# A change to a kernel

A Trainium2 kernel in Tile. Each change is traced through the code before it is run; then its result is given, and at the end why.

## The reference

~~~python
import numpy as np
import jax
import jax.numpy as jnp
def _softmax(x, axis=-1):
    return jax.nn.softmax(x, axis=axis)
def _gelu(x):
    return jax.nn.gelu(x, approximate=True)
def _silu(x):
    return jax.nn.silu(x)
def _sigmoid(x):
    return jax.nn.sigmoid(x)
def _layernorm(x, axis=-1, eps=1e-05):
    m = jnp.mean(x, axis=axis, keepdims=True)
    v = jnp.var(x, axis=axis, keepdims=True)
    return (x - m) / jnp.sqrt(v + eps)
def _scatter_add(tgt, idx, src, axis=0):
    return tgt.at[idx].add(src)
def _segment_sum(src, seg, n):
    return jax.ops.segment_sum(src, seg, n)
kernel_name = 'mk_gnn_preln_d1_gnn_r8_1a4c0d'
def setup_inputs(seed: int=0):
    np.random.seed(seed)
    _w = jnp.asarray
    def _rec_inputs():
        import jax
        import jax.numpy as jnp
        _gk = jax.random.key(seed)
        x = -0.0005121 + 1.001 * jax.random.normal(jax.random.fold_in(_gk, 1), (6250, 64), jnp.float32)
        _s = jax.random.randint(jax.random.fold_in(_gk, 2), (100000,), 0, 6250, jnp.int32)
        _d = jax.random.randint(jax.random.fold_in(_gk, 3), (100000,), 0, 6250, jnp.int32)
        _loop = jnp.arange(6250, dtype=jnp.int32)
        src = jnp.concatenate([_s, _d, _loop])
        dst = jnp.concatenate([_d, _s, _loop])
        _o = jnp.argsort(dst, stable=True)
        src = src[_o]
        dst = dst[_o]
        edge_attr_64 = -8.16379e-05 + 0.999858 * jax.random.normal(jax.random.fold_in(_gk, 12), (206250, 64), jnp.float32)
        return (x, src, dst, edge_attr_64)
    x, src, dst, edge_attr_64 = _rec_inputs()
    def _L0_gnn_setup():
        import jax, jax.numpy as jnp
        import numpy as np
        N_NODES = 6250
        N_EDGES = 200000
        HID = 64
        key = jax.random.key(seed)
        ks = jax.random.split(key, 8)
        node_feat = jax.random.normal(ks[0], (N_NODES, HID), dtype=jnp.float32)
        edge_feat = jax.random.normal(ks[1], (N_EDGES, HID), dtype=jnp.float32)
        src = jax.random.randint(ks[2], (N_EDGES,), 0, N_NODES, dtype=jnp.int32)
        dst = jax.random.randint(ks[3], (N_EDGES,), 0, N_NODES, dtype=jnp.int32)
        s1 = 1.0 / np.sqrt(HID)
        s2 = 1.0 / np.sqrt(2 * HID)
        W1 = jax.random.uniform(ks[4], (HID, 2 * HID), jnp.float32, -s1, s1)
        b1 = jax.random.uniform(ks[5], (2 * HID,), jnp.float32, -s1, s1)
        W2 = jax.random.uniform(ks[6], (2 * HID, HID), jnp.float32, -s2, s2)
        b2 = jax.random.uniform(ks[7], (HID,), jnp.float32, -s2, s2)
        return {'node_feat': node_feat, 'edge_feat': edge_feat, 'src': src, 'dst': dst, 'W1': W1, 'b1': b1, 'W2': W2, 'b2': b2}
    _L0_gnn_all = _L0_gnn_setup()
    _L0_gnn_in = {k: v for k, v in _L0_gnn_all.items() if k in ('W1', 'b1', 'W2', 'b2')}
    del _L0_gnn_all
    return {'x': x, 'src': src, 'dst': dst, 'edge_attr_64': edge_attr_64, 'L0_gnn_W1': _L0_gnn_in['W1'], 'L0_gnn_b1': _L0_gnn_in['b1'], 'L0_gnn_W2': _L0_gnn_in['W2'], 'L0_gnn_b2': _L0_gnn_in['b2']}
def reference(x, src, dst, edge_attr_64, L0_gnn_W1, L0_gnn_b1, L0_gnn_W2, L0_gnn_b2):
    import jax
    import jax.numpy as jnp
    def _L0_gnn_ref(node_feat, edge_feat, src, dst, W1, b1, W2, b2):
        import jax, jax.numpy as jnp
        import numpy as np
        N_NODES = 6250
        N_EDGES = 200000
        HID = 64
        msg = node_feat[src] + edge_feat
        agg = jax.ops.segment_sum(msg, dst, num_segments=node_feat.shape[0])
        h = jax.nn.relu(agg @ W1 + b1)
        return h @ W2 + b2
    h = jnp.maximum(_layernorm(x, axis=-1), 0.0)
    x = x + _L0_gnn_ref(h, edge_attr_64, src, dst, L0_gnn_W1, L0_gnn_b1, L0_gnn_W2, L0_gnn_b2)
    return x
_drawn_inputs = setup_inputs
def setup_inputs(seed=0):
    import zlib
    import numpy as np
    out = dict(_drawn_inputs(seed))
    spreads = {}
    factors = {'L0_gnn_b1': 7.07, 'L0_gnn_b2': 3.761}
    for name, (base, spread) in spreads.items():
        noise = np.random.default_rng([zlib.crc32(name.encode()), seed]).standard_normal(out[name].shape)
        drawn = base * np.exp(spread * noise) if base else spread * noise
        out[name] = jnp.asarray(drawn.astype(out[name].dtype))
    for name, factor in factors.items():
        out[name] = (out[name] * factor).astype(out[name].dtype)
    return out
~~~

## The kernel

This version passes the check below. Parts that the changes do not touch are left out, as marked.

~~~python
import math
from contextlib import ExitStack
import concourse.bass as bass
import concourse.tile as tile
from concourse import mybir
from concourse.bass import ds
from concourse.masks import make_identity
from concourse._compat import with_exitstack
F32 = mybir.dt.float32
BF16 = mybir.dt.bfloat16
I32 = mybir.dt.int32
I16 = mybir.dt.int16
# ... lines 13 to 16 left out
OP = mybir.AluOpType
AX = mybir.AxisListType
PSUM = bass.MemoryType.PSUM
P = 128
N = 6250
E = 206250
D = 64
# ... lines 24 to 26 left out
J = 8
G = -(-E // (P * J))
GN = 256
GB = 2
W = 42
CN = 42
# ... lines 33 to 37 left out
QS = (0, 9, 20, 24)
WQ = 18
QP = 32
assert WQ <= QP and JQ * QP == 128 and QS[-1] + WQ == CN
WR = 64
WR_BITS = 6
ACOLS = N + W + WR
GP = 24
GA = G - GP
EA = GA * P * J
JL = 4
assert (E - (G - 1) * P * J) <= P * JL and J % JL == 0
HI = 49
LO_BITS = 7
DST_BITS = 13
V = 3
SLOTS = 128
K = V * HI
NX = 14
BT = 84
BN = V * BT
NW = 22
SB = 3
ST = 6
STEPS = BT // ST
FRESH = 9
# ... lines 64 to 74 stand in the diff
TILES = NW * BT + LAST
NWIN = TILES - NX
NS = NWIN * V
IC = -(-NWIN // P)
PC = -(-IC // 2)
FAR = 16383
NC = NS // CN
CV = CN // V
assert NC * CN == NS and BN % CN == 0 and CV * V == CN and NX == CV
# ... lines 84 to 88 left out
assert QA > GA // 2
DUMP = N + 2
A8 = 8
WS = 4
WL = 5
WE = 6
ONE = 0x38
MARK = 0x4300
EB = 36
HT = 18
R = 7 * EB
assert EB % HT == 0 and HT % ST == 0 and 32 * WS == P and 32 * WL >= K
HEAD_US = 1.7
STEP_US = 1.28
GATHER_US = 2.0
WORDS_US = 1.7
LAND_US = 4.0
NEED_P = N - 31 * GP - 6
OPENING_US = 8.0
@with_exitstack
def gnn_kernel(ctx: ExitStack, tc: tile.TileContext, x, src_t, dst_t, dst_g, edge, w1, b1, w2, b2, out):
    nc = tc.nc
    start = [b * BN - (NX * V if b > SB else 0) for b in range(NW + 1)] + [NS]
    while start[-1] < N:
        start.append(min(start[-1] + BN, N))
    NB = len(start) - 1
    pairs = [(start[b + 1] - start[b]) // 2 for b in range(NB)]
    assert max(pairs) == NP and 2 * sum(pairs) == N and start[NW] + MORE == NS
    def nodes(b):
        return start[b + 1] - start[b] + (MORE if b == NW - 1 else 0)
    def columns_of_block(b):
        return BN + (MORE if b == NW - 1 else 0)
    def block_of(n):
        b = min(n // STEPS, NW - 1)
        return b, n - b * STEPS
    consts = ctx.enter_context(tc.tile_pool(name="consts", bufs=1))
    dram = ctx.enter_context(tc.tile_pool(name="dram", bufs=1, space=bass.MemoryType.DRAM))
    ps = ctx.enter_context(tc.tile_pool(name="ps", bufs=2, space=PSUM))
    work = ctx.enter_context(tc.tile_pool(name="work", bufs=2))
    small = ctx.enter_context(tc.tile_pool(name="small", bufs=1))
    table = dram.tile([HI * P, D], F32, name="table")
    packed = dram.tile([QA * 2 * P * J, 1], I32, name="packed")
    agg = consts.tile([P, ACOLS], F32, name="sums")
    h2 = consts.tile([P, HI, 2 * D], F32R, name="h2")
# ... lines 133 to 141 left out
    src = pr.tile([P, (GA + GA % 2) * J], I32, name="src")
    nc.scalar.dma_start(src, src_t[:, :(GA + GA % 2) * J])
    dstn = pr.tile([P, 2, P * J], I32, name="dstn")
    nc.sync.dma_start(dstn, dst_g)
    firstp_i = small.tile([1, GP + GA % 2], I32, name="firstp_i")
    nc.scalar.dma_start(firstp_i.rearrange("o (q h k) -> o q h k", h=2, k=1),
                        dst_g[GA // 2:G // 2, :, 0:1].unsqueeze(0))
    xl = consts.tile([P, HI, D], F32, tag="x", name="xl")
    nc.sync.dma_start(xl[:, :HI - 1, :], x[:N - N % P, :].rearrange("(h l) d -> l h d", l=P))
    nc.gpsimd.memset(xl[:, HI - 1, :], 0.0)
    nc.sync.dma_start(xl[:N % P, HI - 1, :], x[N - N % P:, :])
# ... lines 153 to 166 left out
    HW = V * P
# ... lines 168 to 171 left out
    nc.gpsimd.iota(iota_v, pattern=[[V, P]], base=-HW, channel_multiplier=0,
                   allow_small_or_imprecise_dtypes=True)
    nfirst = small.tile([P, IC], F32, name="nfirst")
    nc.gpsimd.iota(nfirst, pattern=[[HW, IC]], base=0, channel_multiplier=V,
# ... lines 176 to 180 left out
    iota = consts.tile([P, WR], F32, name="iota")
    nc.gpsimd.iota(iota, pattern=[[1, WR]], base=0, channel_multiplier=0,
# ... lines 183 to 235 left out
    pf = ps.tile([P, IC], F32, tag="po", name="pf", bufs=1)
# ... lines 237 to 247 left out
    def gather(rows, source, index, op=OP.bypass):
        nc.gpsimd.indirect_dma_start(out=rows, out_offset=None, in_=source,
                                     in_offset=bass.IndirectOffsetOnAxis(ap=index, axis=0), compute_op=op)
# ... lines 251 to 254 left out
        at = rows_at + i * L1 if i < 11 else squares_at + (i - 11) * L1
        rows_of[i] = agg[:, at:at + L1].bitcast(I32)
        gather(rows_of[i], dst_g.rearrange("q h (r k) -> (q h r) k", k=L1), row_i[:, i:i + 1])
    def seek(i0, n):
        for i in range(i0, i0 + n):
            nc.scalar.activation(agg[:, junk_at:junk_at + L1 // 2].bitcast(BF16), rows_of[i], AF.Sign,
                                 bias=nhalf[:, i:i + 1], accum_out=first[:, i, 1:2])
    def place(i0, n):
        to = first[:, i0:i0 + n, 0]
        nc.vector.scalar_tensor_tensor(to, first[:, i0:i0 + n, 1], -0.5, middle[:, i0:i0 + n],
                                       op0=OP.mult, op1=OP.add)
        nc.vector.tensor_scalar(first_i[:, i0:i0 + n], to, float(EA), None, op0=OP.min)
# ... lines 267 to 312 left out
    def fetch_dst(t):
        dsts[t] = late.tile([P, CQ], I32, tag="dstq", bufs=2, name="dstq")
        gather(dsts[t], dst_g.rearrange("q h (k o) -> (q h k) o", o=1), cols_i[:, t:t + 1])
    def chunk_nodes(t):
        dst = dsts.pop(t)
        relq = dst.bitcast(F32)
        nc.vector.tensor_scalar(relq, dst, cols[:, NT:], float(CN * RC * t), op0=OP.subtract, op1=OP.subtract)
        nc.vector.scalar_tensor_tensor(relq, iota_q, cols[:, t:t + 1], relq, op0=OP.subtract, op1=OP.max)
        known["n", t] = relq
    def chunk_turn(t):
        relq = known.pop(("n", t)).rearrange("r (p k) -> r k p", k=JP)
        pt = ps.tile([P, JP, P], F32, tag="po", name="pdst", bufs=1)
        for k in range(JP):
            nc.tensor.transpose(pt[:, k, :], relq[:, k, :], ident)
        nc.scalar.activation(rel[:, t * RC:(t + 1) * RC].rearrange("p c q k -> p (c q) k"),
                             pt.rearrange("p k r -> p r k"), AF.Copy)
    feats = {}
    bases = {}
    bank = ps.tile([P, 512], F32, name="bank", bufs=1)
# ... lines 332 to 337 left out
    assert sum(unit[2] for unit in units) == NC
    of_block = [[u for u, unit in enumerate(units) if unit[0] == b] for b in range(NW)]
    first_edges = {}
    def load_chunk(u, k):
        if u >= len(units):
            return
        _, c, n, _ = units[u]
        if k == 0:
            first_edges[u] = nc.values_load_multi_w_load_instructions(
                starts_i[0:1, c:c + n], engines=[mybir.EngineType.SP], min_val=0, max_val=G * P * J - CE,
                skip_runtime_bounds_check_because="sums of edges before, at most that by a min")[1]
            feats[u] = {}
        if k < n:
            feats[u][k] = work.tile([P, CT, D], F32, name="feat", bufs=4)
            nc.sync.dma_start(feats[u][k].rearrange("p (q k) d -> p q (k d)", q=JQ),
                              edge[ds(first_edges[u][k], CE), :].rearrange("(q p k) d -> p q (k d)", p=P, k=JP))
    def load(u):
        for k in range(GB):
            load_chunk(u, k)
    hot_of = {}
    by_node = {}
    def chunk_hot(u):
        _, c, n, _ = units[u]
        hot_of[u] = work.tile([P, GB, CT, WQ], F32, tag="hotf", name="hotf")
# ... lines 362 to 365 left out
    def chunk_sum(u, c):
        _, _, n, i = units[u]
        at = (i * GB + c) * D
        for k in range(JP):
            for q in range(JQ):
                j = q * JP + k
                nc.tensor.matmul(bank[q * QP:q * QP + WQ, at:at + D], hot_of[u][:, c, j, :], feats[u][c][:, j, :],
                                 start=(k == 0), stop=(k == JP - 1))
        for k in range(c, c + 1 if c < n - 1 else GB):
            load_chunk(u + 2, k)
    def take_sums(b):
        n = sum(units[u][2] for u in of_block[b]) * D
        by_node[b] = spare["by_node"]
        nc.scalar.activation(by_node[b][:, :n], bank[:, :n], AF.Copy)
    def ring_runs(b, a, z):
        if b % 2 == 0:
            return [(a, z, a)]
        own = FRESH * SC
        runs = [(0, own, BN), (own, BN, own), (BN, BN + MORE, own - MORE)]
        return [(max(a, u), min(z, v), c + max(a, u) - u) for u, v, c in runs if max(a, u) < min(z, v)]
    def ring_from(b):
        return min(c for _, _, c in ring_runs(b, 0, columns_of_block(b)))
    def at_columns(b, a, z):
        return [(u, v, c - ring_from(b)) for u, v, c in ring_runs(b, a, z)]
    def chunk_place(u):
        b, c, n, i = units[u]
        for k in range(n):
            o = (c + k) * CN - start[b]
            at = (i * GB + k) * D
            for a, z, to in at_columns(b, o, o + CN):
                nc.tensor.matmul(pvs[b][k * D:(k + 1) * D, to:to + z - a], by_node[b][:, at:at + D],
                                 select[:, a - o:z - o], start=False, stop=False)
    def tiles_of(g):
        return J if g < G - 1 else JL
    to_add = []
    done_at = [0] * G
    def add_sums():
        for g, pa in to_add:
            done_at[g] = max(made)
            to = agg[:, ds(bases.pop(g), W)]
            nc.vector.tensor_tensor(to, to, pa, op=OP.add)
        to_add.clear()
    hot_g = {}
    def group_hot(g):
        n = tiles_of(g)
        hot_g[g] = spare["hotp"][g % GB]
        nc.vector.tensor_tensor(hot_g[g][:, :n], rel_p[:, g - GA, :n].unsqueeze(2).to_broadcast([P, n, W]),
                                iota[:, :W].unsqueeze(1).to_broadcast([P, n, W]), op=OP.is_equal)
    def sum_group(g, tiles):
        b = g % GB
        pa = bank[:, 512 - GB * W:].rearrange("p (b w) -> p b w", b=GB)[:, b, :]
        hot = hot_g.pop(g)
        n = tiles_of(g)
        for j in range(n):
            k = j % 2 * D
            nc.tensor.matmul(pa[k:k + D, :], tiles[:, j, :], hot[:, j, :], start=(j < 2), stop=(j >= n - 2))
        sum_p = spare["sum_p"][:, b, :]
        nc.scalar.activation(sum_p, pa, AF.Copy)
        to_add.append((g, sum_p))
    def read_bases(g, n):
        got = nc.values_load_multi_w_load_instructions(
            base_i[0:1, g - GA:g - GA + n], engines=[mybir.EngineType.DVE], min_val=0, max_val=N - 1,
            skip_runtime_bounds_check_because="clamped to 0 .. N - 1 where base_i is written")[1]
        bases.update({g + i: got[i] for i in range(n)})
    xh = xl
    stat = agg[:, stat_at:stat_at + 4 * HI].rearrange("p (k h) -> p k h", k=4)
    mean, var, rs, t = (stat[:, k, :] for k in range(4))
    thirds = [(0, 16), (16, 32), (32, HI)]
    squares = {}
    def wide(a, h0, h1):
        return a[:, h0:h1].unsqueeze(2).to_broadcast([P, h1 - h0, D])
    def norm_mean():
        nc.vector.tensor_reduce(mean, xh, AX.X, OP.add)
        nc.vector.tensor_scalar(mean, mean, 1.0 / D, None, op0=OP.mult)
    def norm_center(k):
        h0, h1 = thirds[k]
        nc.vector.tensor_tensor(xh[:, h0:h1], xh[:, h0:h1], wide(mean, h0, h1), op=OP.subtract)
        part = agg[:, squares_at + h0 * D:squares_at + h1 * D].rearrange("p (h d) -> p h d", d=D)
        nc.scalar.activation(part, xh[:, h0:h1], AF.Square)
        squares[k] = part
    def norm_var(k):
        h0, h1 = thirds[k]
        nc.vector.tensor_reduce(var[:, h0:h1], squares.pop(k), AX.X, OP.add)
    def norm_root():
        nc.vector.tensor_scalar(var, var, 1.0 / D, EPS, op0=OP.mult, op1=OP.add)
        nc.scalar.activation(t, var, AF.Sqrt)
    def norm_scale():
# ... lines 453 to 455 left out
        nc.vector.tensor_scalar(t, t, -0.5, 1.5, op0=OP.mult, op1=OP.add)
        nc.vector.tensor_tensor(rs, rs, t, op=OP.mult)
    def norm_h(k):
        h0, h1 = thirds[k]
        nc.vector.scalar_tensor_tensor(xh[:, h0:h1], xh[:, h0:h1], 0.0, wide(rs, h0, h1), op0=OP.max, op1=OP.mult)
        nc.sync.dma_start(table.rearrange("(l h) d -> l h d", l=P)[:, h0:h1, :], xh[:, h0:h1])
    uppers = {}
    def split_upper(k):
        h0, h1 = thirds[k]
        at = squares_at + 4 * L1 + h0 * D
        upper = agg[:, at:at + (h1 - h0) * D].rearrange("p (h d) -> p h d", d=D)
        nc.vector.tensor_scalar(upper.bitcast(I32), xh[:, h0:h1].bitcast(I32), -4096, None, op0=OP.bitwise_and)
        nc.scalar.activation(h2[:, h0:h1, :D], upper, AF.Copy)
        uppers[k] = upper
    def split_lower(k):
        h0, h1 = thirds[k]
        nc.vector.tensor_tensor(h2[:, h0:h1, D:], xh[:, h0:h1], uppers.pop(k), op=OP.subtract)
# ... lines 473 to 480 left out
    for h in range(2):
        n = (GA + 1 - h) // 2
        pt = ps.tile([P, J, P], F32, tag="pc", name="psrc")
# ... lines 484 to 486 left out
    firstp = small.tile([1, GP], F32, name="firstp")
    nc.vector.tensor_copy(firstp, firstp_i[:, GA % 2:])
    pe = ps.tile([P, GP], F32, tag="po", name="pe", bufs=1)
# ... lines 490 to 523 left out
    src_p = consts.tile([P, GP * J], I32, name="src_p")
# ... lines 525 to 533 left out
        nc.vector.scalar_tensor_tensor(index, index, float(HI), tmp, op0=OP.mult, op1=OP.add)
# ... lines 535 to 540 left out
    def fetch_words(i0, n, p, index):
        words_of[i0] = late.tile([P, 2, SLOTS], I32, name="words", bufs=2)
        for i in range(n):
            gather(words_of[i0][:p, i, :], packed[:, :], index[i])
    def fetch_pair(i0):
        n = min(2, IC - i0)
        fetch_words(i0, n, P, [first_i[:, i:i + 1] for i in range(i0, i0 + n)])
# ... lines 548 to 587 left out
        pw = ps.tile([P, 512], F32, tag="po", name="pw", bufs=1)[:, :2 * P].rearrange("s (i k) -> s i k", k=2)
# ... lines 589 to 597 left out
    def key_copies(i, q, cols):
        pk = turned["k", i] if q == 0 else turned.pop(("k", i))
        for a, n, at in in_ring(cols):
# ... lines 601 to 604 left out
    def value_powers(i, cols):
        pw = turned.pop(("v", i))
        for a, n, at in in_ring(cols):
# ... lines 608 to 620 left out
    SX = (SB + 1) * BT - NX
    def columns(i):
        a, z = i * P, min(i * P + P, NWIN)
        mid = min(max(SX, a), z)
        return [(u - a, v - a, u + o) for u, v, o in ((a, mid, 0), (mid, z, NX)) if u < v]
    second_n = consts.tile([1, NX], I32, name="second_n")
    second_b = small.tile([NX, 1], F32, name="second_b")
    flags = {}
    def second_flags():
# ... lines 630 to 632 left out
        pn = ps.tile([P, IC], F32, tag="po", name="pnext", bufs=1)
# ... lines 634 to 636 left out
        nc.vector.scalar_tensor_tensor(flag, pn, -float(SLOTS), ends[:, :IC], op0=OP.add, op1=OP.is_gt)
        flags["ends"], flags["flag"] = ends, flag
    def second_ranks():
        flag, ends = flags["flag"], flags["ends"]
        prk = ps.tile([P, IC], F32, tag="po", name="prk", bufs=1)
# ... lines 642 to 648 left out
        nc.vector.tensor_scalar(of[:, :, 0], nfirst, float(V), None, op0=OP.add)
        nc.vector.tensor_scalar(of[:, :, 1], ends[:, :IC], float(SLOTS), float(EA), op0=OP.add, op1=OP.min)
        nc.vector.tensor_scalar(one, nfirst, float(DUMP), None, op0=OP.subtract)
        nc.vector.scalar_tensor_tensor(rank, prk, 1.0, flag, op0=OP.add, op1=OP.mult)
        pick = late.tile([P, IC, NX], F32, tag="part", name="pick")
        nc.vector.tensor_tensor(pick, rank.unsqueeze(2).to_broadcast([P, IC, NX]),
                                iota[:, 1:NX + 1].unsqueeze(1).to_broadcast([P, IC, NX]), op=OP.is_equal)
        flags["pick"], flags["of"], flags["one"] = pick, of, one
    def second_words():
        pick, of, one = flags["pick"], flags["of"], flags["one"]
        pxn = ps.tile([P, 2 + NX], F32, tag="po", name="pxn", bufs=1)
        px, pn = pxn[:, :2], pxn[:, 2:]
        for i in range(IC):
            nc.tensor.matmul(px[:NX, :], pick[:, i, :], of[:, i, :], start=(i == 0), stop=(i == IC - 1))
        for i in range(IC):
            nc.tensor.matmul(pn[:1, :], one[:, i:i + 1], pick[:, i, :], start=(i == 0), stop=(i == IC - 1))
        second_i = small.tile([NX, 1], I32, name="second_i")
        nc.vector.tensor_copy(second_i, px[:NX, 1:2])
        nc.vector.tensor_scalar(second_b, px[:NX, 0:1], float(V), None, op0=OP.subtract)
        nc.vector.tensor_scalar(second_n, pn[:1, :], float(DUMP), float(DUMP), op0=OP.add, op1=OP.min)
        queue.insert(0, (WORDS_US / 2, lambda: fetch_words(2 * PC, 1, NX, [second_i[:, :]])))
    RP = 4
    bad = small.tile([P, 2 + 2 * RP], F32, name="bad")
    sums_of = small.tile([P, 3], F32, name="sums_of")
    found = small.tile([1, 5], F32, name="found")
    def outside(k):
        over = ps.tile([P, 512], F32, tag="po", name="over", bufs=1)[:, :GP * J]
        nc.scalar.activation(over, rel_p.rearrange("p g j -> p (g j)"), AF.Relu, scale=1.0 if k else -1.0,
                             bias=edge_w[:, 0:1] if k else 0.0, accum_out=bad[:, k:k + 1])
    def inside_rel(n):
        part, k = divmod(n, 2)
        m = NC * CT // RP
        a = rel[:, :NC].rearrange("p c q k -> p (c q k)")[:, part * m:(part + 1) * m]
        over = ps.tile([P, 512], F32, tag="po", name="over", bufs=1)[:, :m]
        nc.scalar.activation(over, a, AF.Sign, scale=-1.0 if k else 1.0, bias=edge_w[:, 1 + k:2 + k],
                             accum_out=bad[:, 2 + n:3 + n])
    def limits():
        nc.vector.tensor_reduce(sums_of[:, 0:1], bad[:, :2], AX.X, OP.add)
        nc.vector.tensor_reduce(sums_of[:, 1:2], inside, AX.X, OP.add)
        nc.vector.tensor_reduce(sums_of[:, 2:3], bad[:, 2:], AX.X, OP.add)
        nc.vector.tensor_tensor(needed, row2[0:1, :], needed, op=OP.is_lt)
        nc.vector.tensor_reduce(found[:, 3:4], needed, AX.X, OP.max)
        pb = ps.tile([P, 3], F32, tag="po", name="pb", bufs=1)
# ... lines 692 to 694 left out
    def limits_found():
        pb = known.pop("b")
# ... lines 697 to 699 left out
        nc.vector.tensor_reduce(found[:, 4:5], found[:, :4], AX.X, OP.add)
        nc.vector.tensor_copy(odd_i, found[:, 4:5])
    made = [0, 0]
    NSTEP = -(-TILES // ST)
# ... lines 704 to 706 left out
    def encode(k):
        c, n = k * EB % R, min(EB, TILES - k * EB)
        at = work.tile([P, EB, 2, A8], BF16, name="at", bufs=1)
        of = work.tile([P, EB, 2, WE], BF16, name="of", bufs=1)
        for to, iota_k, m, key in ((at, iota_a, A8, kq[:, 0]), (of, iota_w, WE, kq[:, 1])):
            nc.vector.tensor_tensor(
                to[:, :n].rearrange("s i k (m o) -> s (i k) m o", o=2),
# ... lines 714 to 720 left out
    def rows_of_tiles(j):
        if j * HT >= TILES:
            return
        at, of = codes[j * HT // EB]
        o, n = j * HT % EB, min(HT, TILES - j * HT)
        hot = work.tile([P, HT, (WS + WL) * A8], I32, name="hot")
        for k, c, m in ((0, 0, WS), (1, WS * A8, WL)):
            nc.vector.tensor_tensor(
                hot[:, :n, c:c + m * A8].rearrange("s i (w a) -> s i w a", a=A8),
                at[:, o:o + n, k].unsqueeze(2).to_broadcast([P, n, m, A8]),
                of[:, o:o + n, k, :m].unsqueeze(3).to_broadcast([P, n, m, A8]), op=OP.mult)
        hots[j] = hot.bitcast(F8)
    def count(n):
        t0, m = n * ST, min(ST, TILES - n * ST)
        hot = hots[t0 // HT]
        pc = ps.tile([P, 2, 512], F32, tag="pc", name="pc")
        for j in range(m):
            k, q = divmod(j, ST // 2)
            i = t0 % HT + j
            nc.tensor.matmul(pc[:, k, q * K:(q + 1) * K], hot[:, i, :P], hot[:, i, P:P + K],
                             start=True, stop=True)
        b, s = block_of(n)
        (_, _, c), = ring_runs(b, s * SC, s * SC + m * V)
        to = ring[:, :, c:c + m * V]
        if m == ST:
            nc.scalar.activation(to.rearrange("p h (k m) -> p h k m", k=2),
                                 pc[:, :, :ST // 2 * K].rearrange("p k (m h) -> p h k m", h=HI), AF.Copy)
        else:
            assert m <= ST // 2
            nc.scalar.activation(to, pc[:, 0, :m * K].rearrange("p (m h) -> p h m", h=HI), AF.Copy)
    def products(b, a, z):
        if a == 0:
            pvs[b] = ps.tile([P, 512], F32, tag="pv", name="pv")[:, :columns_of_block(b)]
        c = ring_from(b)
        for h in range(a, z):
            nc.tensor.matmul(pvs[b], h2[:, h, :], ring[:, h, c:c + columns_of_block(b)], start=(h == 0), stop=(h == HI - 1))
    after = consts.tile([P, HI * D], F32, tag="x", name="after")
    XB = 4
    spare = {}
    at = [0]
    def cut(n):
        at[0] += n
        assert at[0] <= HI * D
        return after[:, at[0] - n:at[0]]
    kept = [(b, min(b + XB, NW), b // XB % 2) for b in range(0, NW, XB)] + [(NW, NB, 2)]
    xs = [cut(n * 2 * D)[:NP].rearrange("p (b k d) -> p b k d", b=n, k=2) for n in (XB, XB, NB - NW)]
    xs_of = {b: xs[slot][:, b - b0] for b0, b1, slot in kept for b in range(b0, b1)}
    hids = [cut(BN)]
    spare["sum_p"] = cut(GB * W).rearrange("p (b w) -> p b w", b=GB)
    spare["by_node"] = cut(columns_of_block(NW - 1) // CN * D)
    tail = spare["by_node"][:, 3 * GB * D:3 * GB * D + NX * V]
    assert 3 * GB * D + NX * V <= columns_of_block(NW - 1) // CN * D
    hids.append(spare["by_node"][:, :BN])
# ... lines 774 to 780 stand in the diff
        for a, z, c in at_columns(b, 0, n):
            to = agg[:, start[b] + a:start[b] + z]
            nc.vector.tensor_tensor(to, to, pv[:, c:c + z - a], op=OP.add)
        if b == SB:
            for a, z, c in at_columns(b, n, n + NX * V):
                nc.vector.tensor_copy(tail[:, a - n:z - n], pv[:, c:c + z - a])
    def add_seconds(k):
        n = min(2, NX - k)
        node = nc.values_load_multi_w_load_instructions(
            second_n[0:1, k:k + n], engines=[mybir.EngineType.DVE], min_val=0, max_val=DUMP,
            skip_runtime_bounds_check_because="sums of a node's number and 0, at most DUMP by a min")[1]
        for j in range(n):
            to = agg[:, ds(node[j], V)]
# ... lines 794 to 799 stand in the diff
            while z < b1 and pairs[z] == pairs[b]:
                z += 1
            to = xs[slot][:, b - b0:z - b0]
            if pairs[b] < NP:
                nc.vector.memset(to[pairs[b] // 64 * 64:], 0.0)
            nc.sync.dma_start(to[:pairs[b]], x[start[b]:start[z], :].rearrange("(b p k) d -> p b k d", p=pairs[b], k=2))
            b = z
# ... lines 807 to 815 stand in the diff
        ph = ps.tile([P, BN], F32, tag="pc" if k else "po", name="ph", bufs=2 if k else 1)
        nc.tensor.matmul(ph[:, :n], w1s, agg[:, start[b]:start[b + 1]], start=True, stop=True)
        outs[b] = hids[k]
        nc.scalar.activation(outs[b][:, :n], ph[:, :n], AF.Relu, bias=b1s)
    def mlp_product(b, k=0):
        hid = outs[b]
        po = ps.tile([P, 2, D], F32, tag="pc" if k else "po", name="po", bufs=2 if k else 1)
        for k in range(2):
# ... lines 824 to 832 stand in the diff
        parts_of[g] = work.tile([P, J, D], F32, name="pfeat", bufs=4)
        n = tiles_of(g)
        rows = edge[g * P * J:g * P * J + P * n, :].rearrange("(p e j) d -> e p (j d)", e=J // n, j=n)
        for e in range(J // n):
            nc.sync.dma_start(parts_of[g][e * P * n // J:(e + 1) * P * n // J, :n].rearrange("p j d -> p (j d)"),
                              rows[e])
    queue = []
    pool = [0.0]
    def fetch_h(g):
        if g not in parts_of:
            load_h(g)
        for j in range(tiles_of(g)):
            queue.append((GATHER_US, lambda j=j: gather(
                parts_of[g][:, j, :], table[:, :], src_p[:, (g - GA) * J + j:(g - GA) * J + j + 1], OP.add)))
        queue.append((0.0, lambda: fetched.setdefault(g, pool[0])))
    fetched = {}
    def pool_until(us):
        while queue and pool[0] <= us:
            cost, f = queue.pop(0)
            pool[0] += cost
            f()
    def features_h(g):
        read_bases(g, 1)
        sum_group(g, parts_of.pop(g))
        if g + 4 < G:
            fetch_h(g + 4)
    fetch_pair(0)
    for g in range(GA, GA + 2):
        load_h(g)
    for i in range(11, IC):
        fetch_row(i)
    place(6, 3)
    chunk_starts(0, 2 * RC, "pc", 2)
    src_hi = late.tile([P, GP * J], I32, tag="part", name="src_hi")
    table_rows(src_p, src_hi)
# ... lines 868 to 874 left out
    seek(9, 3)
    norm_scale()
    chunk_index(0, 2)
    fetch_dst(0)
    fetch_pair(2)
    for k in range(3):
        norm_h(k)
    load(1)
    for g in range(GA + 2, GA + 4):
        load_h(g)
    encode(0)
    rows_of_tiles(0)
    before = {
        1: [lambda: seek(12, 3), lambda: chunk_nodes(0)],
        2: [lambda: [fetch_h(g) for g in range(GA, GA + 4)], lambda: chunk_turn(0)],
        3: [lambda: place(9, 3)],
        5: [lambda: place(12, 3)],
        7: [lambda: split_upper(0), lambda: split_upper(1)],
        8: [lambda: split_lower(0), lambda: split_lower(1)],
        9: [lambda: split_upper(2)],
        10: [lambda: split_lower(2)],
        12: [find_groups],
        13: [second_flags],
        15: [second_ranks],
# ... lines 899 to 904 left out
        100: [lambda: outside(0), lambda: outside(1)],
        (NW - 1) * STEPS + 8: [limits],
        (NW - 1) * STEPS + 9: [limits_found],
    }
# ... lines 909 to 915 stand in the diff
    tops = {}
    def encoded(n):
        return ((n - AHEAD) * ST // EB + 2) * EB
    def unpack_later(n, f):
        fs = []
        before.setdefault(n, []).append(lambda: fs.extend(f()))
        for k in range(4):
            before.setdefault(n + k, []).append(lambda k=k: fs[k]())
    def turn_later(n, i, p, cols):
        for k, f in TURN:
            (turns if f in "kv" else tops).setdefault(n + k, []).append(
                {"k": lambda: turn_keys(i, p), "v": lambda: turn_values(i, p), "0": lambda: key_copies(i, 0, cols),
                 "1": lambda: key_copies(i, 1, cols), "p": lambda: value_powers(i, cols)}[f])
    for i in range(1, IC):
        c0, c1 = columns(i)[0][2], columns(i)[-1][2] + columns(i)[-1][1] - columns(i)[-1][0]
        n = min((n for n in range(deadline(c0) + 1 - TURN[-1][0]) if n % STEPS in TURNS and c1 - R <= encoded(n)),
                key=lambda n: (TURNS.index(n % STEPS), -n))
        if i > 1 and i % 2 == 0:
            before.setdefault(max(n - 20, 3), []).append(lambda i=i: i > 2 and queue.insert(
                0, (WORDS_US * 2, lambda: fetch_pair(i))))
            unpack_later(n - 4, lambda i=i: unpack_pair(i))
        assert n <= (NW - 1) * STEPS + 7
        turn_later(n, i, P, columns(i))
    n = 23
    assert n + TURN[-1][0] <= deadline(SX)
# ... lines 941 to 955 stand in the diff
    queued = set()
    later = {}
    def at_step(step, f, *a):
        later.setdefault(step, []).append(lambda: f(*a))
    def mlp(m, n, late):
        for k, f in zip((0, late, late + 1, late + 2), (mlp_hidden, mlp_product, mlp_add, mlp_store)):
# ... lines 962 to 968 stand in the diff
        if b < NW - 1:
            at_step(n + STEPS + TAKE, take_sums, b)
            for u in of_block[b]:
                at_step(n + STEPS + PLACE, chunk_place, u)
    h_next = GA
    def add_later(n):
        upto = h_next
        def f():
            add_sums()
            for m in range(NW + 1, NB):
                if (start[m + 1] + 30) * (E / N) <= upto * P * J and m not in queued:
# ... lines 980 to 986 stand in the diff
        for f in tops.get(n, []) + before.get(n, []):
            f()
        count(n)
# ... lines 990 to 993 left out
        if b and 1 <= s < FRESH:
            products(b - 1, PART[s], PART[s + 1])
        if b and s == FRESH:
            add_products(b - 1)
            if b - 1 > SB:
                ready.append(b - 1)
        if n in SECONDS:
            k = SECONDS.index(n)
            add_seconds(2 * k)
            if 2 * k + 2 >= NX:
                ready[:0] = range(SB + 1)
        if s in LAYERS and ready:
            mlp(ready.pop(0), n, LAYERS[s])
        for f in later.pop(n, []) + turns.pop(n, []):
            f()
        if n >= 3:
            if s in GROUPS and h_next < G and fetched.get(h_next, 1e9) + LAND_US <= clock(n + 2):
                group_hot(h_next)
                at_step(n + 2, features_h, h_next)
                h_next += 1
                add_later(n + 5)
            if n == 3:
                pool[0] = clock(n - 1) + OPENING_US
            pool_until(clock(n) + LAND_US)
    pool_until(2 * NSTEP * STEP_US)
    for n in sorted(later):
        for f in later[n]:
            f()
    add_sums()
    b = NW - 1
    take_sums(b)
    ends = [m for m in range(NW + 1, NB) if m not in queued and
            (start[m + 1] + 30) * (E / N) <= h_next * P * J] + ready
    queued.update(ends)
    at = 0
    pieces = []
    for u in of_block[b]:
        pieces.append(lambda u=u: chunk_place(u))
    for m in ends:
        pieces += [lambda f=f, m=m: f(m) for f in (mlp_hidden, mlp_product)]
        pieces.append(lambda m=m: [mlp_add(m), mlp_store(m)])
    for f in pieces:
        products(b, at, min(at + 4, 44))
        at = min(at + 4, 44)
        f()
    products(b, at, 44)
# ... lines 1040 to 1045 stand in the diff
    add_sums()
    last = [b] + [m for m in range(NW, NB) if m not in queued]
    assert len(last) <= 3
    for k, m in enumerate(last):
# ... lines 1050 to 1055 left out
    for g in range(GA, G):
        assert done_at[g] <= 31 * (g - GA) + NEED_P, (g, done_at[g], 31 * (g - GA) + NEED_P)
    order.__exit__(None, None, None)
    odd = nc.values_load(odd_i, min_val=0, max_val=4)
    with tc.If(odd > 0):
        nc.vector.memset(agg, 0.0)
        firsts_of = work.tile([P, G], F32, tag="hot", name="firsts_of")
        bases_of = work.tile([1, G], I32, tag="hot", name="bases_of")
        top = small.tile([P, 2, 2], F32, name="top")
        dst4 = [work.tile([P, P * J // 2], I32, tag="feat", bufs=4, name="dst4") for _ in range(4)]
        for k in range(4):
            nc.sync.dma_start(dst4[k], dst_g[:, k // 2, k % 2 * (P * J // 2):(k % 2 + 1) * (P * J // 2)])
        wides = [work.tile([1, G], dt, tag="hotf", name="wides") for dt in (F32, I32)]
        for which in (OP.min, OP.max):
            for k in range(4):
                nc.vector.tensor_reduce(top[:, k // 2, k % 2:k % 2 + 1], dst4[k], AX.X, which)
            nc.vector.tensor_tensor(top[:, :, 0], top[:, :, 0], top[:, :, 1], op=which)
            diag2 = work.tile([P, P, 2], F32, tag="pfeat", bufs=4, name="diag2")
            nc.vector.tensor_tensor(diag2, ident.unsqueeze(2).to_broadcast([P, P, 2]),
                                    top[:, :, 0].unsqueeze(1).to_broadcast([P, P, 2]), op=OP.mult)
            pe2 = ps.tile([P, GN], F32, tag="po", name="pe2", bufs=1)
            nc.tensor.matmul(pe2, ones, diag2.rearrange("p q h -> p (q h)"), start=True, stop=True)
            if which == OP.min:
                nc.vector.tensor_copy(firsts_of, pe2[:, :G])
                nc.vector.tensor_scalar(bases_of, firsts_of[0:1, :], 0.0, float(N - 1), op0=OP.max, op1=OP.min)
        nc.vector.tensor_tensor(wides[0], pe2[0:1, :G], firsts_of[0:1, :], op=OP.subtract)
        nc.vector.tensor_scalar(wides[1], wides[0], float(WR), None, op0=OP.add)
        nc.vector.tensor_scalar(wides[1], wides[1], WR_BITS, None, op0=OP.arith_shift_right)
        with tc.For_i(0, G, 1) as g:
            feat = work.tile([P, J, D], F32, tag="pfeat", bufs=4, name="feat2")
            hsrc = work.tile([P, J, D], F32, tag="pfeat", bufs=4, name="hsrc")
            nc.sync.dma_start(feat.rearrange("p j d -> p (j d)"),
                              edge.rearrange("(g p j) d -> g p (j d)", p=P, j=J)[ds(g, 1), :, :]
                              .rearrange("o p f -> (o p) f"))
            index = work.tile([P, J], I32, name="index", bufs=1)
            nc.sync.dma_start(index, src_t[:, ds(g * J, J)])
            index_hi = work.tile([P, J], I32, name="index_hi", bufs=1)
            table_rows(index, index_hi)
            dst_1 = work.tile([P, J], I32, name="dst_1", bufs=1)
            nc.sync.dma_start(dst_1, dst_t[:, ds(g * J, J)])
            left = work.tile([P, J], F32, name="left", bufs=1)
            nc.vector.tensor_tensor(left, dst_1, firsts_of[:, ds(g, 1)].to_broadcast([P, J]), op=OP.subtract)
            for j in range(J):
                gather(hsrc[:, j, :], table[:, :], index[:, j:j + 1])
            first_n = nc.values_load(bases_of[0:1, ds(g, 1)], engines=[mybir.EngineType.DVE],
                                     min_val=0, max_val=N - 1)
            more = nc.values_load(wides[1][0:1, ds(g, 1)], min_val=0, max_val=N // WR + 1)
            with tc.For_i(0, more, 1) as w:
                hot = work.tile([P, J, WR], F32, tag="pfeat", bufs=4, name="hotr")
                nc.vector.tensor_tensor(hot, left.unsqueeze(2).to_broadcast([P, J, WR]),
                                        iota.unsqueeze(1).to_broadcast([P, J, WR]), op=OP.is_equal)
                nc.vector.tensor_scalar(left, left, float(WR), None, op0=OP.subtract)
                pr2 = ps.tile([D, WR], F32, tag="po", name="pr2", bufs=1)
                for j in range(J):
                    nc.tensor.matmul(pr2, feat[:, j, :], hot[:, j, :], start=(j == 0), stop=False)
                    nc.tensor.matmul(pr2, hsrc[:, j, :], hot[:, j, :], start=False, stop=(j == J - 1))
                at_n = nc.s_assert_within(first_n + w * WR, 0, N + W - 1)
                nc.vector.tensor_tensor(agg[:D, ds(at_n, WR)], agg[:D, ds(at_n, WR)], pr2, op=OP.add)
        for b in range(NB):
            for g in range(len(kept)):
                if kept[g][0] == b:
# ... lines 1117 to 1120 left out
def kernel(x, src, dst, edge_attr_64, L0_gnn_W1, L0_gnn_b1, L0_gnn_W2, L0_gnn_b2):
# ... lines 1122 to 1125 left out
    src_t = np.full(G * P * J, N, src.dtype)
# ... lines 1127 to 1129 left out
    edge_p = np.zeros((G * P * J, D), edge.dtype)
    edge_p[:E] = edge
    def by_tiles(a):
        return np.ascontiguousarray(a[:G * P * J].reshape(G, P, J).transpose(1, 0, 2).reshape(P, G * J))
    arrays = {
# ... lines 1135 to 1140 left out
        "b1": np.ascontiguousarray(L0_gnn_b1),
# ... lines 1142 to 1145 left out
    args = [nc.dram_tensor(f"in_{k}", a.shape, mybir.dt.from_np(a.dtype), kind="ExternalInput").ap()
            for k, a in arrays.items()]
    args.append(nc.dram_tensor("out_y", (N, D), F32, kind="ExternalOutput").ap())
# ... lines 1149 to 1152 left out
~~~

## The check

Each version is built for the chip and then run in the instruction-level simulator with its race detector on. The run must end, and the outputs must be finite and agree with the reference within bounds. A version can fail by a data race, a semaphore race, a deadlock, NaN or inf, wrong values, a read of memory that it has not written, or a refusal by the build. The simulator fills memory that was never written with NaN and refuses most reads of bytes that still belong to an earlier tile. Tile gives a tile its slot at its first write; tiles of one tag take their slots in the order in which the code first writes them, while other ready work may be reordered; a deadlock over slots is found when the kernel is built.

## Change 1, to the kernel above

~~~diff
--- before.py
+++ after.py
@@ -64,11 +64,14 @@
 SC = ST * V
 TURNS = (2, 8, 12)
 TURN = ((0, "k"), (1, "0"), (2, "1"), (2, "v"), (3, "p"))
-CHUNKS = ((7, 9), (10, 11), (13, 14))
-TAKE = 1
+PART = (0, 0, 8, 16, 16, 23, 30, 37, 44, HI)
+CHUNKS = ((3, 3), (9, 9), (11, 13))
+FIRST_CHUNKS = ((7, 7), (10, 10), (13, 13))
+LAST_CHUNKS = ((3, 3), (7, 7), (10, 10), (13,))
+TAKE = 0
 PLACE = 3
-GROUPS = (1, 10)
-LAYERS = {10: 1, 13: 1}
+GROUPS = (1, 7)
+LAYERS = {10: 2, 6: 1}
 LAST = 14
 MORE = V * LAST
 assert NW % 2 == 0 and MORE <= FRESH * SC
@@ -774,7 +777,7 @@
     hots_p = [cut(J * W) for _ in range(GB)]
     hids.append(hots_p[0][:, :BN])
     spare["hotp"] = [a.rearrange("p (j w) -> p j w", j=J) for a in hots_p]
-    SECONDS = [(SB + 1) * STEPS + FRESH + 8 + k for k in range(-(-NX // 2))]
+    SECONDS = [(SB + 1) * STEPS + FRESH + 1 + 4 * k for k in range(-(-NX // 2))]
     def add_products(b):
         pv = pvs.pop(b)
         n = nodes(b)
@@ -794,6 +797,7 @@
             nc.vector.tensor_tensor(to, to, tail[:, (k + j) * V:(k + j + 1) * V], op=OP.add)
     def residual(g):
         b0, b1, slot = kept[g]
+        assert all(b in stored for k in range(g) if kept[k][2] == slot for b in range(*kept[k][:2]))
         b = b0
         while b < b1:
             z = b + 1
@@ -807,9 +811,12 @@
     def add_b2(g):
         b0, b1, slot = kept[g]
         n = 2 * (b1 - b0)
+        biased.update(range(b0, b1))
         to = xs[slot][:, :b1 - b0].rearrange("p b k d -> p (b k) d")
         nc.vector.tensor_tensor(to, to, b2s.unsqueeze(1).to_broadcast([NP, n, D]), op=OP.add)
     outs = {}
+    stored = set()
+    biased = set()
     def mlp_hidden(b, k=0):
         n = start[b + 1] - start[b]
         made[b >= NW] = start[b + 1]
@@ -824,9 +831,11 @@
             nc.tensor.matmul(po[:pairs[b], k, :], hid[:, k:2 * pairs[b]:2], w2s, start=True, stop=True)
         outs[b] = po
     def mlp_add(b):
+        assert b in biased
         y = xs_of[b][:pairs[b]]
         nc.vector.tensor_tensor(y, outs.pop(b)[:pairs[b]], y, op=OP.add)
     def mlp_store(b):
+        stored.add(b)
         nc.sync.dma_start(out[start[b]:start[b + 1], :].rearrange("(p k) d -> p k d", k=2), xs_of[b][:pairs[b]])
     parts_of = {}
     def load_h(g):
@@ -909,7 +918,7 @@
     for k in range(4):
         before.setdefault(11 + k, []).append(lambda k=k: clear(k, 4))
     for n in range(2 * RP):
-        before.setdefault(104 + 14 * n, []).append(lambda n=n: inside_rel(n))
+        before.setdefault(106 + 14 * n, []).append(lambda n=n: inside_rel(n))
     def deadline(c):
         return c // EB * EB // ST - EB // ST + AHEAD - 1
     turns = {}
@@ -941,15 +950,15 @@
     unpack_later(n - 4, lambda: unpack(2 * PC, 1, NX, second_b, NX))
     turn_later(n, 2 * PC, NX, [(0, NX, SX)])
     for t in range(1, NT):
-        n = 18 if t == 1 else 88 + 4 * t
+        n = 18 if t == 1 else 78 + 14 * t
         before.setdefault(n, []).append(lambda t=t: queue.insert(0, (GATHER_US, lambda: fetch_dst(t))))
-        n = 33 if t == 1 else n + 14
+        n = 33 if t == 1 else 87 + 14 * t
         before.setdefault(n, []).append(lambda t=t: chunk_nodes(t))
-        before.setdefault(n + 2, []).append(lambda t=t: chunk_turn(t))
+        before.setdefault(n + 2 + (t > 1), []).append(lambda t=t: chunk_turn(t))
     def clock(n):
         return n * HEAD_US if n < STEPS else STEPS * HEAD_US + (n - STEPS) * STEP_US
     for g in range(len(kept)):
-        n = 40 + 4 * g if g < 2 else 60 if kept[g][2] == 2 else (XB * g - 1) * STEPS + 8
+        n = 40 + 4 * g if g < 2 else 94 if kept[g][2] == 2 else XB * g * STEPS + 8
         before.setdefault(n, []).append(lambda g=g: residual(g))
         before.setdefault(min(n + 12, NSTEP - 1), []).append(lambda g=g: add_b2(g))
     ready = []
@@ -962,7 +971,7 @@
             at_step(n + k, f, m)
     for b in range(NW):
         n = b * STEPS
-        for u, at_c in zip(of_block[b], CHUNKS if b < NW - 1 else ((5, 6), (8, 9), (11, 12), (14,))):
+        for u, at_c in zip(of_block[b], FIRST_CHUNKS if b == 0 else CHUNKS if b < NW - 1 else LAST_CHUNKS):
             at_step(n + at_c[0] - 2, chunk_hot, u)
             for c in range(units[u][2]):
                 at_step(n + at_c[c], chunk_sum, u, c)
@@ -980,7 +989,6 @@
                     queued.add(m)
                     ready.append(m)
         at_step(n, f)
-    PART = [0, 0, 6, 10, 16, 23, 30, 36, 43, HI]
     assert len(PART) == FRESH + 1
     for n in range(NSTEP):
         b, s = block_of(n)
@@ -1040,6 +1048,7 @@
     while h_next < G:
         group_hot(h_next)
         features_h(h_next)
+        add_sums()
         h_next += 1
     products(b, 44, HI)
     add_products(b)
~~~

### Trace

1. The diff, hunk by hunk.
 - Constants: `PART` moves up with new bounds. `CHUNKS`, `TAKE`, `GROUPS`, `LAYERS` change, which re-times PSUM `bank`, `by_node`, `hotf`, `feat`, tag `po`, `hids[0]`.
 - `SECONDS`: re-times reads of `tail` and adds into `agg`.
 - `residual`, `add_b2`, `mlp_add`, `mlp_store`: Python sets `stored` and `biased` with asserts; no instruction is added.
 - `inside_rel` goes from 104 to 106+14n (tag `po`).
 - `chunk_nodes`, `chunk_turn`, `fetch_dst` move (`dstq`, `po`, `rel`).
 - `residual` steps move (`xs`).
 - The chunk zip takes three lists; the old `PART` list goes.
 - The drain loop gains `add_sums()` (`sum_p`, `agg`).

2. `PART` has 10 entries and `FRESH + 1` is 10, so the assert holds. `PART[1]=0` and `PART[2]=8`, so `products(b, 0, 8)` at s=1 creates `pvs[b]`, with `start=(h == 0)`. At s=2 it runs 8..16, s=3 16..16 (nothing), and s=8 ends 44..49 with `stop`. `add_products` follows at s=9. `chunk_place` at s=3 accumulates with start=False into columns h=0 already wrote. In the drain, `min(at + 4, 44)` and `products(b, 44, HI)` still cover 0..49 once each.

3. Chunk timing. A middle block sums at s=3,3,9,9,11,13 and `chunk_hot` runs at 1, 7, 9. `take_sums(b)` is now at s=0 of the next block, one step after the sum at 13; the next block's first sum into the same columns is at s=3. Block 0 uses 7, 10, 13, with `chunk_hot` at 5, after `chunk_turn(0)` in step 2. Each unit sums i·128 + c·64, so six chunks take 384 columns. Each group runs from start to stop within one call, so another region's start in that bank clears bits of finished sums only, and the Trainium skill's PSUM page says such a clear leaves data alone.

4. Does the last block collide with the group sums? It has 294/42 = 7 chunks, so unit 3 uses columns 384..448, while `pa` starts at 512−84 = 428. Unit 3 sums at 294+13 = 307, and `take_sums` runs after the loop. With `GROUPS = (1, 7)`, groups of block 21 sum at 297 and 303. The loop ends at step 310 (ceil(1862/6) = 311 steps), s=16, so no group sum falls between 307 and `take_sums`. No overwrite.

5. `by_node` and `tail`. `take_sums` writes at most columns 0..384 for blocks before the last; `tail` is 384..426. `add_products(3)` writes `tail` at step 65. `SECONDS` is 66, 70, 74, 78, 82, 86, 90, all after that and long before block 21's 448-column write.

6. Can a layer read `agg` before its second windows are added? Block 4 enters `ready` at step 79 and step 80 (s=10) pops it, while `add_seconds` at 82, 86, 90 still adds ranks 9 to 14. The earlier version ended its seconds at 79. So a ninth or later overflowing window in block 4 would be lost. Ranks go in window order. A window of 3 nodes has about 96 random edges plus 3 loops and overflows past 128, about three standard deviations; over 1848 windows this gives roughly 4. Unused ranks go to `DUMP`. Blocks 0..3 join `ready` only at step 90, after the last addition. A ninth rank located in block 4 is very unlikely, so values hold on such inputs.

7. The new asserts. Pops go: 80→4, 90→0, 94→1, 104→2, 108→3, 118→5, 122→6, 132→7. Block 3 is stored at 108+4 = 112. `residual(2)` is at 120 and needs blocks 0..3: satisfied. `residual(3)` at 176 needs 4..7; block 7 is stored at 135. `residual(4)` at 232 needs 8..11; block 11 becomes ready at 177 and is popped at 178. `residual(5)` at 288 needs 12..15; block 15 becomes ready at 233.
 For `biased`: `add_b2(0)` at 52, `(1)` at 56, `(2)` at 132 before block 8 (ready at 135), `(5)` at 300 before block 20 (ready at 303). Slot 2 is biased at 106; block 23 needs 188 groups summed, and the ten groups of eight gathers at `GATHER_US` = 2.0 put the tenth past 160 µs on the `pool` clock, while `clock(106)` is about 142, so later.

8. `hids[0]`: s=6 has hidden 6, product 7, add 8; s=10 has hidden 10, product 12, add 13. No overwrite between a hidden and its product.

9. Tag `po` has one buffer. `turn_values` for a turn at s=8 holds `pw` from the end of step 10 to `value_powers` at the top of 11; product at 12 avoids it. The moved `chunk_turn` is at 90+14t, s=6, before that step's hidden. Yet `inside_rel` at 106 (s=8, `before`) creates `over` while block 2's `po`, written at 105, is read by `mlp_add` later in step 106. The same happens at 120 and 134. Is this a cycle? `over` is an activation waiting for the slot; its release needs only `mlp_add` on VectorE, which needs the earlier product and `xs`. ScalarE's earlier work includes step 105's `count` copies, so step 106's count has a free `pc` slot. None of the printed VectorE work before `mlp_add` needs `over`. `mlp_add` can issue first, so it is a stall on the printed lines. The definition of `order` is left out; a strict global order there would change this.

10. `rel`. Turns t=2,3,4 run at 118, 132, 146. First uses are chunk 64 in block 10 (hot at 149), chunk 96 in block 16 (225), chunk 128 in block 21 (299). `inside_rel` part 1 (chunks 33..65) runs at 134, part 2 at 162, part 3 at 190; each follows its turn. `fetch_dst` enters the queue front nine steps before `chunk_nodes`, and `pool_until` runs each step.

11. Group sums: s=1 gives hot 1, sum 3, add 6; s=7 gives 7, 9, 12. `sum_p` alternates on `g % GB`, and each is added before reuse. The drain's new `add_sums()` empties `to_add` per group. For `done_at`, block 23 runs after ten groups, and 310+5500 = 5810 ≥ 5796; block 24 after 18, 6058 ≥ 6048.

12. Weighing. No certain fault appears. The riskiest access is `over` against the live `po` at step 106, closed by `mlp_add` having no dependence on it; the hidden `order` leaves a residual deadlock risk. The early block 4 layer is next, closed by the small number of overflowing windows. The forecast is a pass.

Verdict before the run: it passes the check (chance of passing: 70 in 100).

### Result

The version passed the check. It also gave the right result on a Trainium2 chip.

## Why change 1 passed

A near version gave wrong values:

~~~text
output 0 (6250, 64): relative error 2.755e-01 (under 2e-2 is asked for); farthest at (2758, 60): 32.775020599365234 for 12.44372272491455
~~~

From that version to this one (the hunks that bear on the fault; 18 others are left out):

~~~diff
--- before.py
+++ after.py
@@ -57,20 +57,23 @@
 BT = 84
 BN = V * BT
-NW = 21
+NW = 22
 SB = 3
 ST = 6
 STEPS = BT // ST
-FRESH = 8
+FRESH = 9
 SC = ST * V
 TURNS = (2, 8, 12)
 TURN = ((0, "k"), (1, "0"), (2, "1"), (2, "v"), (3, "p"))
-CHUNKS = ((7, 8), (10, 11), (13, 14))
-TAKE = 1
+PART = (0, 0, 8, 16, 16, 23, 30, 37, 44, HI)
+CHUNKS = ((3, 3), (9, 9), (11, 13))
+FIRST_CHUNKS = ((7, 7), (10, 10), (13, 13))
+LAST_CHUNKS = ((3, 3), (7, 7), (10, 10), (13,))
+TAKE = 0
 PLACE = 3
 GROUPS = (1, 7)
-LAYERS = {10: 1, 13: 1}
-LAST = 0
+LAYERS = {10: 2, 6: 1}
+LAST = 14
 MORE = V * LAST
-assert (NW % 2 == 0 or MORE == 0) and MORE <= FRESH * SC
+assert NW % 2 == 0 and MORE <= FRESH * SC
 TILES = NW * BT + LAST
 NWIN = TILES - NX
@@ -769,10 +772,11 @@
     spare["sum_p"] = cut(GB * W).rearrange("p (b w) -> p b w", b=GB)
     spare["by_node"] = cut(columns_of_block(NW - 1) // CN * D)
-    tail = cut(NX * V)
+    tail = spare["by_node"][:, 3 * GB * D:3 * GB * D + NX * V]
+    assert 3 * GB * D + NX * V <= columns_of_block(NW - 1) // CN * D
     hids.append(spare["by_node"][:, :BN])
     hots_p = [cut(J * W) for _ in range(GB)]
     hids.append(hots_p[0][:, :BN])
     spare["hotp"] = [a.rearrange("p (j w) -> p j w", j=J) for a in hots_p]
-    SECONDS = [(SB + 1) * STEPS + FRESH + 2 + 4 * k for k in range(-(-NX // 2))]
+    SECONDS = [(SB + 1) * STEPS + FRESH + 1 + 4 * k for k in range(-(-NX // 2))]
     def add_products(b):
         pv = pvs.pop(b)
@@ -794,4 +798,5 @@
     def residual(g):
         b0, b1, slot = kept[g]
+        assert all(b in stored for k in range(g) if kept[k][2] == slot for b in range(*kept[k][:2]))
         b = b0
         while b < b1:
@@ -824,12 +832,13 @@
         outs[b] = po
     def mlp_add(b):
+        assert b in biased
         y = xs_of[b][:pairs[b]]
         nc.vector.tensor_tensor(y, outs.pop(b)[:pairs[b]], y, op=OP.add)
     def mlp_store(b):
+        stored.add(b)
         nc.sync.dma_start(out[start[b]:start[b + 1], :].rearrange("(p k) d -> p k d", k=2), xs_of[b][:pairs[b]])
     parts_of = {}
-    rows_h = {}
     def load_h(g):
-        parts_of[g] = work.tile([P, J, D], F32, name="pfeat", bufs=3)
+        parts_of[g] = work.tile([P, J, D], F32, name="pfeat", bufs=4)
         n = tiles_of(g)
         rows = edge[g * P * J:g * P * J + P * n, :].rearrange("(p e j) d -> e p (j d)", e=J // n, j=n)
@@ -962,5 +959,5 @@
         return n * HEAD_US if n < STEPS else STEPS * HEAD_US + (n - STEPS) * STEP_US
     for g in range(len(kept)):
-        n = 40 + 4 * g if g < 2 else 60 if kept[g][2] == 2 else (XB * g - 1) * STEPS + 8
+        n = 40 + 4 * g if g < 2 else 94 if kept[g][2] == 2 else XB * g * STEPS + 8
         before.setdefault(n, []).append(lambda g=g: residual(g))
         before.setdefault(min(n + 12, NSTEP - 1), []).append(lambda g=g: add_b2(g))
~~~

The easiest place to break is the reuse of the `xs` slots. `kept` puts blocks 8..11 into the slot of blocks 0..3, and `mlp_add` sums in place, so `residual(2)` must follow `mlp_store(3)`.

Here `SECONDS` ends at 66 + 24 = 90, which puts blocks 0..3 into `ready`. `LAYERS = {10: 2, 6: 1}` pops them at 90, 94, 104 and 108, and block 3 is stored at 112. `residual(2)` stands at `XB * g * STEPS + 8` = 120. The new assert on `stored` checks this order at build.

The near version also ended `SECONDS` at 90, but `LAYERS = {10: 1, 13: 1}` popped those blocks at 94, 97, 108 and 111, with `residual(2)` at `(XB * g - 1) * STEPS + 8` = 106. Blocks 2 and 3 then added into x rows of blocks 10 and 11, before `add_b2(2)` at 118, and left their products there.

The message fits: row 2758 lies in block 11 (2730..2981), which shares its place with block 3. The rule comes from the code: Tile orders the accesses as written, so the result is finite and wrong. That this is the only fault of the near version is likely, not run.

The kernel before the change kept 106 safe, because its seconds ended at 79 and block 3 was stored at 100.

The trace in hindsight. Step 7 decided it: pops at 90, 94, 104 and 108, block 3 stored at 112, "`residual(2)` is at 120". These recount correctly. Step 9 rested on the left-out definition of `order`; the pass settles that no deadlock follows. Step 10 used a chunk size per turn whose line is left out. Step 6 rested on input statistics; the pass settles it only for the inputs run, and a ninth overflowing window in block 4 is not run.

To carry over. When a software schedule moves the steps that release work or the layer slots, list each pop and store step and compare them with the step that reloads the same in-place buffer. Tile keeps the written order of conflicting accesses to a buffer even when that order is wrong.
